# A change to a kernel

A Trainium2 kernel in raw Bass. Each change is traced through the code before it is run; then its result is given, and at the end why.

## The inputs

From the reference program:

~~~python
kernel_name = 'mk_xattn_seq_d1_seqx_r2_4a6faf'
~~~

The reference program's inputs, by name, type and shape:

~~~text
x: float32 [2, 2048, 512]
ctx_1024: float32 [2, 77, 512]
L0_xattn_enc_in_w: float32 [1536, 512]
L0_xattn_enc_in_b: float32 [1536]
L0_xattn_enc_out_w: float32 [512, 512]
L0_xattn_enc_out_b: float32 [512]
L0_xattn_enc_ff1_w: float32 [2048, 512]
L0_xattn_enc_ff1_b: float32 [2048]
L0_xattn_enc_ff2_w: float32 [512, 2048]
L0_xattn_enc_ff2_b: float32 [512]
L0_xattn_enc_n1_s: float32 [512]
L0_xattn_enc_n1_b: float32 [512]
L0_xattn_enc_n2_s: float32 [512]
L0_xattn_enc_n2_b: float32 [512]
L0_xattn_enc_rel: float32 [256, 16]
L0_xattn_dec_sa_in_w: float32 [1536, 512]
L0_xattn_dec_sa_in_b: float32 [1536]
L0_xattn_dec_sa_out_w: float32 [512, 512]
L0_xattn_dec_sa_out_b: float32 [512]
L0_xattn_dec_ca_in_w: float32 [1536, 512]
L0_xattn_dec_ca_in_b: float32 [1536]
L0_xattn_dec_ca_out_w: float32 [512, 512]
L0_xattn_dec_ca_out_b: float32 [512]
L0_xattn_dec_ff1_w: float32 [2048, 512]
L0_xattn_dec_ff1_b: float32 [2048]
L0_xattn_dec_ff2_w: float32 [512, 2048]
L0_xattn_dec_ff2_b: float32 [512]
L0_xattn_dec_n1_s: float32 [512]
L0_xattn_dec_n1_b: float32 [512]
L0_xattn_dec_n2_s: float32 [512]
L0_xattn_dec_n2_b: float32 [512]
L0_xattn_dec_n3_s: float32 [512]
L0_xattn_dec_n3_b: float32 [512]
L0_xattn_dec_rel_self: float32 [256, 16]
L0_xattn_dec_rel_cross: float32 [256, 16]
~~~

## The kernel

This version passes the check below. Parts that the changes do not touch are left out, as marked.

~~~python
from contextlib import ExitStack
import concourse.bass as bass
from concourse import mybir
F32 = mybir.dt.float32
F32R = mybir.dt.float32r
ALU = mybir.AluOpType
ACT = mybir.ActivationFunctionType
AX_X = mybir.AxisListType.X
P = 128
B, T, S, D, H, DFF = 2, 2048, 77, 512, 16, 2048
HD = D // H
KC = D // P
# ... lines 13 to 15 left out
NG = TOK // GW
GB = T // GW
TT = GW // P
HC = P // HD
NPAIR = H // 2
KB = T // P
SP = S + 1
VW = HD + 1
QK = 3 * HD + 1
SCALE = float(HD) ** -0.5
# ... lines 26 to 70 left out
def encoder(k, io, dr, ident, identr):
    nc = k.nc
    with k:
# ... lines 74 to 79 left out
        cols = k.sb("enc_cols", [P, io["enc_cols"].shape[1]])
        vrow = k.sb("enc_vrow", [S, 2, D])
        bias = k.sb("enc_bias", [S, HC, KC, S])
        G = k.sb("rel_rows", [H, 5, GL])
        far_sa = k.sb("rel_far_sa", [H, 1])
        far_ca = k.sb("rel_far_ca", [H, 1])
# ... lines 86 to 93 left out
        sc = k.sb("enc_sc", [S, H, S])
        mx = k.sb("enc_mx", [S, H])
        den = k.sb("enc_den", [S, H])
        rden = k.sb("enc_rden", [S, H])
        prT = k.sb("enc_prT", [S, HC, KC, S])
# ... lines 99 to 104 left out
        cv = k.sb("enc_cv", [S, B, H, VW])
# ... lines 106 to 123 left out
        def _(sp):
            sp.dma_start(xT[:], io["ctxT"]).then_inc(s["x"], 16)
            sp.dma_start(cols[:], io["enc_cols"]).then_inc(s["cols"], 16)
            sp.dma_start(G[:], io["rel_rows"]).then_inc(s["grow"], 16)
            sp.dma_start(wqkv[:], io["enc_wqkv"]).then_inc(s["wqkv"], 16)
            sp.dma_start(vrow[:], io["enc_vrow"].partition_broadcast(S)).then_inc(s["vrow"], 16)
            sp.dma_start(wo[:], io["enc_wo"]).then_inc(s["wo"], 16)
            sp.dma_start(wff1[:], io["enc_wff1"]).then_inc(s["wff1"], 16)
            sp.dma_start(wff2[:], io["enc_wff2"]).then_inc(s["wff2"], 16)
            sp.dma_start(wkv[:], io["enc_wkv"]).then_inc(s["wkv"], 16)
            sp.wait_ge(s["g"], 2)
            sp.dma_start(dr["rows"].ap(), G[:]).then_inc(s["gs"], 16)
            sp.wait_ge(s["gs"], 16)
            W = 5 * GL
            sp.dma_start(dr["en_B"].ap(), bass.AP(dr["rows"], 4 * GL + S - 1, [[W, H], [-1, S], [1, S]])).then_inc(s["gs"], 16)
            sp.wait_ge(s["gs"], 32)
            for j in range(HC):
                sp.dma_start(bias[:, j, :, :],
                             dr["en_B"].ap().rearrange("(c j) p k -> j p c k", j=HC)[j]).then_inc(s["bias"], 16)
            sp.dma_start(dr["sa_T"].ap(), bass.AP(dr["rows"], P - 1, [[W, H], [-1, P], [1, 2 * P]])).then_inc(s["gx"], 16)
            sp.dma_start(dr["sa_U"].ap(), bass.AP(dr["rows"], GL + P - 1, [[W, H], [-1, P], [1, 2 * P]])).then_inc(s["gx"], 16)
            sp.dma_start(dr["ca_T"].ap(), bass.AP(dr["rows"], 2 * GL + S - 1, [[W, H], [-1, S], [1, 2 * P]])).then_inc(s["gx"], 16)
            sp.dma_start(dr["ca_U"].ap(), bass.AP(dr["rows"], 3 * GL + 2 * P - 1, [[W, H], [-1, 2 * P], [1, S]])).then_inc(s["gx"], 16)
            sp.wait_ge(s["cl"], KC)
            for b in range(B):
                for hl, t in enumerate((ckh, ckl)):
                    sp.dma_start(dr["ck"].ap()[b, hl].rearrange("(c p) t -> p c t", p=P),
                                 raw(t[:, :, b * S:(b + 1) * S])).then_inc(s["out"], 16)
            sp.wait_ge(s["cv"], B)
            for b in range(B):
                sp.dma_start(dr["cv"].ap()[:, b].rearrange("a p e -> p a e"),
# ... lines 155 to 164 left out
        def _(pe):
# ... lines 166 to 174 left out
            for n, (kind, m) in enumerate(UNITS):
# ... lines 176 to 193 left out
                elif kind == "att":
# ... lines 195 to 197 left out
                    else:
                        pe.wait_ge(s["ptc"], HC * m)
                    for j in range(HC):
                        rows = slice(j * HD, (j + 1) * HD)
# ... lines 202 to 206 left out
                    for j in range(HC):
# ... lines 208 to 210 left out
                    pe.wait_ge(s["ptc"], HC * (m + 1))
                    pe.wait_ge(s["v"], B)
                    for j in range(HC):
                        for c in range(KC):
                            h = c * HC + j
                            last = pe.matmul(out[j * HD:(j + 1) * HD, c * S:(c + 1) * S],
                                             v[:, m, h * HD:(h + 1) * HD], prT[:, j, c, :], start=True, stop=True)
# ... lines 218 to 253 left out
        def _(dve):
            dve.memset(ones[:], 1.0 / D).then_inc(s["ones"], 1)
            dve.memset(cv[:, :, :, HD:VW], 1.0).then_inc(s["one"], 1)
# ... lines 257 to 268 left out
            for n, (kind, m) in enumerate(UNITS):
# ... lines 270 to 298 left out
                elif kind == "att":
                    dve.wait_ge(s["st"], m + 1)
                    dve.wait_ge(s["bias"], 16 * HC)
                    for j in range(HC):
                        dve.scalar_tensor_tensor(sc[:, j * KC:(j + 1) * KC, :], head[j][0:S, :, 0:S], SCALE,
                                                 bias[:, j, :, :], ALU.mult, ALU.add).then_inc(s["sc"], 1)
                    dve.wait_ge(s["sc"], HC * (m + 1))
                    dve.tensor_reduce(mx[:], sc[:], AX_X, ALU.max).then_inc(s["mx"], 1)
                    dve.wait_ge(s["mx"], m + 1)
                    dve.tensor_tensor(sc[:], sc[:], mx[:].unsqueeze(2).to_broadcast([S, H, S]),
# ... lines 309 to 314 left out
                    dve.tensor_tensor(sc[:], sc[:], rden[:].unsqueeze(2).to_broadcast([S, H, S]),
                                      ALU.mult).then_inc(s["nrm"], 1)
                    dve.wait_ge(s["pt"], m + 1)
                    for j in range(HC):
# ... lines 319 to 341 left out
                else:
                    ready(n)
                    dve.wait_ge(s["one"], 1)
                    dve.tensor_tensor(cv[:, m, :, 0:HD], out[0:S, :].rearrange("p (h d) -> p h d", h=H),
                                      vrow[:, 1, :].rearrange("p (h d) -> p h d", h=H), ALU.add).then_inc(s["cv"], 1)
# ... lines 347 to 363 left out
        self.ident, self.cols = ident, sb_cols
# ... lines 365 to 424 left out
    def pair(self, par, c, cols=slice(None)):
        return self.hi[:, par, c, cols], self.lo[:, par, c, cols]
class Step:
    def __init__(self, t, i, unroll=2, nbuf=2):
        self.t, self.i, self.unroll, self.nbuf = t, i, unroll, nbuf
    def __add__(self, k):
        return Step(self.t, self.i + k, self.unroll, self.nbuf)
    @property
    def n(self):
        return self.t * self.unroll + self.i
    def __rmul__(self, k):
        return self.t * (self.unroll * k) + self.i * k
    @property
    def par(self):
        return self.i % self.nbuf
    @property
    def uses(self):
        return self.t * (self.unroll // self.nbuf) + self.i // self.nbuf
    def cols(self, width):
        start = self.t * (self.unroll * width) + self.i * width
        return slice(start, start + width) if isinstance(start, int) else bass.ds(start, width)
def run(engine, count, slot, unroll=2, nbuf=2):
    for i in range(unroll):
        slot(Step(0, i, unroll, nbuf), unroll)
    with engine.Fori(1, count // unroll - 1) as t:
        for i in range(unroll):
            slot(Step(t, i, unroll, nbuf), unroll)
    for i in range(unroll):
        slot(Step(count // unroll - 1, i, unroll, nbuf), unroll - 1 - i)
def decoder_qkv(k, io, dr, ident):
    nc = k.nc
    NM = 2 * KC + TT
    with k:
        wh = k.sb("qkv_wh", [P, KC, 3 * D], F32R)
        wl = k.sb("qkv_wl", [P, KC, 3 * D], F32R)
        W = SplitWeights(k, "qkv_w", [(io["sa_wqkv"][:, c], wh[:, c, :], wl[:, c, :]) for c in range(KC)], 3 * D)
        lncols = k.sb("qkv_lncols", [P, 2, KC])
        bcol = k.sb("qkv_bcol", [P, 2 * KC])
# ... lines 463 to 467 left out
        norm = Norm(k, "ln1", lncols, ident)
# ... lines 469 to 471 left out
        def _(sp):
            def load_x(g):
                waits(sp, norm.s["normed"], TT * g - TT)
                sp.dma_start(x[:, g.par], io["x"][:, g.cols(TT), :]).then_inc(s[f"x{g.par}"], 16)
            load_x(Step(0, 0))
            sp.dma_start(lncols[:], io["ln1"]).then_inc(s["cols"], 16)
            sp.dma_start(bcol[:], io["sa_bqk"]).then_inc(s["cols"], 16)
            sp.dma_start(bvrow[:], io["sa_bv"].partition_broadcast(P)).then_inc(s["cols"], 16)
            for n in range(KC):
                W.load(sp, n)
            load_x(Step(0, 1))
            def slot(g, left):
                if left >= 2:
                    load_x(g + 2)
                for m in range(2 * KC):
                    sp.wait_ge(s["ev"], NM * g + m + 4)
                    c = m % KC
                    dst = dr["qk"][m // KC]
# ... lines 490 to 492 left out
                sp.dma_start(dr["v"][:, :, g.cols(TT), :].rearrange("a p k e -> p a k e"),
# ... lines 494 to 500 left out
        def _(pe):
            norm.start(pe)
            pe.sem_inc(s["ev"], 3)
            norm.transpose(pe, Step(0, 0))
# ... lines 505 to 521 left out
        def _(act):
            act.wait_ge(s["cols"], 48)
            norm.root(act, Step(0, 0))
            norm.scale(act, Step(0, 0), 0, (s["mm"], 0))
            def slot(g, left):
                if left:
                    norm.root(act, g + 1)
                for m in range(2 * KC):
# ... lines 530 to 533 left out
                    act.activation(qst[:, m % 4, 0, :], ring[m % 4][:], ACT.Identity,
                                   bias=bcol[:, m:m + 1]).then_inc(s["hi"], 1)
            run(act, NG, slot)
        @block.vector
        def _(dve):
            dve.memset(vst[:, :, :, :, :, HD:VW].rearrange("p a b c d e -> p (a b c d e)"), 1.0).then_inc(s["one"], 1)
            dve.wait_ge(s["x0"], 16)
            norm.normalise(dve, Step(0, 0), x[:, 0])
            for n in range(KC):
                W.split(dve, n)
            norm.low(dve, Step(0, 0), 0)
            dve.wait_ge(s["cols"], 48)
            dve.wait_ge(s["one"], 1)
            def slot(g, left):
# ... lines 548 to 550 left out
                for m in range(NM):
# ... lines 552 to 554 left out
                    if m < 2 * KC:
                        dve.wait_ge(s["hi"], 2 * KC * g + m + 1)
                        dve.scalar_tensor_tensor(qst[:, m % 4, 1, :], out[:], bcol[:, m:m + 1],
                                                 raw(qst[:, m % 4, 0, :]), ALU.add, ALU.subtract).then_inc(s["ev"], 1)
                    else:
# ... lines 560 to 563 left out
                        dve.tensor_tensor(vst[:, g.par, :, i, :, 0:HD], out[:].rearrange("p (a h d) -> p a h d", a=NPAIR, h=2),
# ... lines 565 to 619 left out
def attention(k, name, dr, ident, identr, causal, weights):
# ... lines 621 to 646 left out
    with k:
# ... lines 648 to 662 left out
        def place(n):
            return Step(n.t, n.i // B, n.unroll // B), n.i % B
        @block.sync
        def _(sp):
            def load(n):
# ... lines 668 to 670 left out
                q, kk = dr["qk"][0], dr["qk"][1] if causal else dr["ck"].ap()[b]
                rows = pair.cols(2 * HD)
                if causal:
                    heads = pair.cols(2)
                    sp.dma_start(raw(ub[to][:]), dr["sa_U"].ap()[heads].rearrange("h p j -> p h j")).then_inc(done, 16)
                for part_n, half in enumerate(halves):
# ... lines 677 to 680 left out
                    for part_, hl in enumerate((0, 0, 1)):
                        sp.dma_start(raw(qs[to][part_ * HD:(part_ + 1) * HD, :, half]),
                                     q[hl, rows, tok].rearrange("(h d) t -> d h t", d=HD)).then_inc(done, 16)
                    for part_, hl in enumerate((0, 1, 0)):
                        sp.dma_start(raw(ks[to][part_ * HD:(part_ + 1) * HD, :, cols]),
                                     kk[hl, rows, keys].rearrange("(h d) t -> d h t", d=HD)).then_inc(done, 16)
                heads = pair.cols(2)
                if causal:
                    sp.dma_start(vs[to][:].rearrange("p k h e -> p k (h e)"),
                                 dr["v"][pair.cols(1), :, b * KB:(b + 1) * KB, :].rearrange("a p k e -> (a p) k e"))\
                      .then_inc(done, 16)
                    sp.dma_start(tb[to][:], dr["sa_T"].ap()[heads].rearrange("h p j -> p h j")).then_inc(done, 16)
                else:
                    sp.dma_start(vs[to][:].rearrange("p k h e -> p k (h e)"),
                                 dr["cv"].ap()[pair.cols(1), b:b + 1].rearrange("a k p e -> (a p) k e")).then_inc(done, 16)
                    sp.dma_start(tb[to][:], dr["ca_T"].ap()[heads].rearrange("h p j -> p h j")).then_inc(done, 16)
                    for i in range(2):
                        sp.dma_start(raw(ub[to][:, i, :, 0:S]), dr["ca_U"].ap()[heads][i].rearrange("(a p) j -> p a j", p=P))\
                          .then_inc(done, 16)
            def store(n, g):
                pair, b = place(n)
                sp.wait_ge(s["out"], GB * n + g + 2)
                for h in range(2):
                    sp.dma_start(dr["o"][pair.cols(2)][h, :, b * T + g * GW:b * T + (g + 1) * GW],
                                 osb[64 * h:64 * h + VW, g % 2, :]).then_inc(s[f"st{g % 2}"], 16)
            for n in range(nbuf - 1):
                load(Step(0, n, unroll, nbuf))
            def row(n, half):
                sp.wait_ge(s["red"], NM * n + turns[half] + 2)
                for h in range(2):
                    sp.dma_start(raw(qs[n.par][3 * HD:QK, h, half * T // 2:(half + 1) * T // 2]),
                                 raw(neg[h * KB // 2:(h + 1) * KB // 2, half])).then_inc(s[f"row{half}"], 16)
            for n in range(ahead):
                row(Step(0, n, unroll, nbuf), 0)
                if n < ahead - 1:
                    row(Step(0, n, unroll, nbuf), 1)
# ... lines 717 to 740 left out
        def _(pe):
            for name_ in ("exp", "av", "out", "red"):
                pe.sem_inc(s[name_], 1)
            def max_step(n, a):
# ... lines 745 to 756 left out
                for c0, h, qb, k0, w, bias in mms:
                    last = pe.matmul(out[:, c0:c0 + w], qs[n.par][0:3 * HD, h, qb * P:(qb + 1) * P],
                                     ks[n.par][0:3 * HD, h, k0:k0 + w], start=True, stop=bias is None)
# ... lines 760 to 785 left out
            for n in range(ahead):
                for a in range(NM - (n == ahead - 1)):
                    max_step(Step(0, n, unroll, nbuf), a)
            scores(Step(0, 0, unroll, nbuf), 0)
# ... lines 790 to 816 left out
        def _(dve):
            for t in ks:
                dve.memset(raw(t[3 * HD:QK]), 1.0).then_inc(s["init"], 1)
            dve.memset(part[:], NEG).then_inc(s["init"], 1)
            if not causal:
                for t, u_ in zip(ks, ub):
                    dve.memset(raw(t[0:3 * HD, :, S:SP]), 0.0).then_inc(s["init"], 1)
                    dve.memset(raw(u_[:, :, :, S:SP]), 0.0).then_inc(s["init"], 1)
            for t in ov:
                dve.memset(t[:], 0.0).then_inc(s["init"], 1)
            for t in mp:
                dve.memset(t[:], 0.0).then_inc(s["init"], 1)
            dve.wait_ge(s["init"], inits)
            def reduce(n, a):
                _, red = msteps[a]
                dve.wait_ge(s["chunk"], NM * n + a + 1)
                if a in turns:
                    half = turns.index(a)
                    waits(dve, s[f"row{half}"], 32 * n)
                    dve.tensor_scalar(neg[:, half], mp[a % 2][0:KB, 0:P], -1.0, None, ALU.mult).then_inc(s["red"], 1)
                    return
                w, h, qb, chunk = red
                if a == 0:
                    waits(dve, s["max"], 2 * n)
                if causal:
                    dve.tensor_reduce(part[:, h, qb, chunk:chunk + 1], mp[a % 2][:, 0:w], AX_X, ALU.max)\
                       .then_inc(s["red"], 1)
                else:
                    dve.tensor_reduce(part[:, :, qb:qb + 2, 0], mp[a % 2][:].rearrange("p (h i k) -> p h i k", h=2, i=2)[:, :, :, 0:w],
                                      AX_X, ALU.max).then_inc(s["red"], 1)
                if a in last_of:
                    half = last_of.index(a)
                    dve.wait_ge(s["red"], NM * n + a + 2)
                    dve.tensor_reduce(rmax[:, half].rearrange("p (h b) -> p h b", h=2),
                                      part[:, :, half * KB // 2:(half + 1) * KB // 2, :], AX_X, ALU.max)\
                       .then_inc(s["max"], 1)
            def bias(n, u):
                _, _, _, w, t0 = units[u]
                if w:
                    dve.wait_ge(s["scores"], NU * n + u + 1)
                    tile = st[u % 2][0:KR, :, 0:w]
                    dve.tensor_tensor(tile, tile, tb[n.par][:, :, t0:t0 + w], ALU.add).then_inc(s["bias"], 1)
            def empty(n, u):
                if u in ends:
                    g = ends[u]
                    dve.wait_ge(s["av"], NU * n + u + 2)
                    waits(dve, s[f"st{g % 2}"], (32 * GB // 2) * n + 32 * (g // 2))
                    dve.tensor_copy(osb[:, g % 2, :], ov[g % 2][:]).then_inc(s["out"], 1)
            for n in range(ahead):
                for a in range(NM - (n == ahead - 1)):
                    reduce(Step(0, n, unroll, nbuf), a)
            bias(Step(0, 0, unroll, nbuf), 0)
            def slot(n, left):
                for u in range(NU):
                    if u + 1 < NU:
                        bias(n, u + 1)
                    elif left:
                        bias(n + 1, 0)
                    if u:
                        empty(n, u - 1)
                    for d, a in steps_at.get(u, ()):
                        if left >= d:
                            reduce(n + d, a)
                empty(n, NU - 1)
            run(dve, N, slot, unroll, nbuf)
def attention_out(k, name, io, dr, ident, w, src, dst, wq):
    nc = k.nc
    wo_h, wo_l = w
    with k:
        ot = k.sb(f"{name}o_ot", [P, 2, KC, GW])
        rb = k.sb(f"{name}o_rb", [P, 2, KC, GW])
        oh = k.sb(f"{name}o_oh", [P, 2, KC, GW], F32R)
        ol = k.sb(f"{name}o_ol", [P, 2, KC, GW], F32R)
        y = k.sb(f"{name}o_y", [P, 2, TT, D])
        sums = k.sb(f"{name}o_sums", [P, B * T * H // P])
        inv = k.sb(f"{name}o_inv", [P, B * T * H // P])
        brow = k.sb(f"{name}o_brow", [P, D])
        ops = [k.ps(f"{name}_ops{i}", [P, GW]) for i in range(4)]
        s = k.sems(f"{name}_out", "cols sums inv invst o0 o1 y0 y1 mul hi lo mm biased y st0 st1")
        if wq:
            lncols = k.sb(f"{name}o_lncols", [P, 2, KC])
            bcol = k.sb(f"{name}o_bcol", [P, KC])
            qst = k.sb(f"{name}o_qst", [P, 2, 2, GW], F32R)
            qps = [k.ps(f"{name}_qps{i}", [P, GW]) for i in range(2)]
            norm = Norm(k, f"{name}_ln", lncols, ident)
            sq = k.sems(f"{name}q", "mm hi ev held q0 q1")
        block = k.block()
        ncol = 48 if wq else 16
# ... lines 905 to 925 stand in the diff
            def load_y(g):
                waits(sp, s[f"st{g.par}"], 16 * g.uses)
# ... lines 928 to 936 stand in the diff
            store_y(Step(0, 0))
# ... lines 938 to 943 stand in the diff
                    load_y(g + 2)
                if wq:
                    for m in range(KC):
                        sp.wait_ge(sq["ev"], KC * g + m + 2)
                        sp.sem_inc(sq["held"], 1)
                        sp.dma_start(dr["qk"][0][:, m * P:(m + 1) * P, g.cols(GW)].rearrange("l p t -> p l t"),
                                     raw(qst[:, m % 2])).then_inc(sq[f"q{m % 2}"], 16)
            run(sp, NG, slot)
            for i in range(2):
                sp.wait_ge(s[f"st{i}"], 16 * NG // 2)
                if wq:
                    sp.wait_ge(sq[f"q{i}"], 16 * NG * KC // 2)
        @block.gpsimd
        def _(pool):
            pool.wait_ge(s["cols"], ncol)
            def slot(g, left):
                pool.wait_ge(s[f"y{g.par}"], 16 * g.uses + 16)
                for i in range(TT):
                    pool.tensor_tensor(y[:, g.par, i, :], y[:, g.par, i, :], brow[:], ALU.add).then_inc(s["biased"], 1)
            run(pool, NG, slot)
        @block.tensor
        def _(pe):
            if wq:
                norm.start(pe)
                pe.sem_inc(sq["ev"], 1)
            def project(g):
                waits(pe, s["y"], TT * g)
                for i in range(TT):
                    t = slice(i * P, (i + 1) * P)
                    if i == 0:
                        pe.wait_ge(s["lo"], KC * g + KC)
                    product(pe, ops[i][:], [((oh[:, g.par, c, t], ol[:, g.par, c, t]), (wo_h[:, c, :], wo_l[:, c, :]))
                                            for c in range(KC)]).then_inc(s["mm"], 1)
            project(Step(0, 0))
            if wq:
                norm.transpose(pe, Step(0, 0))
            def slot(g, left):
                if left:
                    project(g + 1)
                if wq:
                    norm.wait_ready(pe, g)
                    for m in range(KC):
                        waits(pe, sq["ev"], KC * g + m)
                        cols = slice(m * P, (m + 1) * P)
                        product(pe, qps[m % 2][:], [((wq[0][:, c, cols], wq[1][:, c, cols]), norm.pair(g.par, c))
                                                    for c in range(KC)]).then_inc(sq["mm"], 1)
                    if left:
                        norm.transpose(pe, g + 1)
# ... lines 992 to 998 stand in the diff
                    if c == 0:
                        waits(act, s["mm"], TT * g - TT)
# ... lines 1001 to 1006 stand in the diff
            def slot(g, left):
                if wq and left:
                    norm.root(act, g + 1)
                if wq:
                    for m in range(KC):
                        act.wait_ge(sq["mm"], KC * g + m + 1)
                        waits(act, sq[f"q{m % 2}"], 32 * g + 16 * (m // 2))
                        act.activation(qst[:, m % 2, 0, :], qps[m % 2][:], ACT.Identity,
                                       bias=bcol[:, m:m + 1]).then_inc(sq["hi"], 1)
                if left >= 2:
                    high(g + 2)
                if wq and left:
                    norm.scale(act, g + 1, 1 - g.par, (sq["mm"], KC * g))
            run(act, NG, slot)
        @block.vector
# ... lines 1022 to 1028 stand in the diff
                    dve.tensor_tensor(ot[:, g.par, c, :], ot[:, g.par, c, :], rb[:, g.par, c, :], ALU.mult)\
                       .then_inc(s["mul"], 1)
                for c in range(KC):
                    dve.wait_ge(s["hi"], KC * g + c + 1)
                    dve.tensor_tensor(ol[:, g.par, c, :], ot[:, g.par, c, :], raw(oh[:, g.par, c, :]), ALU.subtract)\
                       .then_inc(s["lo"], 1)
            def residual(g):
                for i in range(TT):
                    dve.wait_ge(s["mm"], TT * g + i + 1)
                    dve.wait_ge(s["biased"], TT * g + i + 1)
                    dve.tensor_tensor(y[:, g.par, i, :], ops[i][:], y[:, g.par, i, :], ALU.add).then_inc(s["y"], 1)
                if wq:
                    dve.wait_ge(s["y"], TT * g + TT)
                    norm.normalise(dve, g, y[:, g.par])
# ... lines 1043 to 1048 stand in the diff
                if left:
                    residual(g + 1)
                if wq:
                    for m in range(KC):
                        dve.wait_ge(sq["hi"], KC * g + m + 1)
                        dve.scalar_tensor_tensor(qst[:, m % 2, 1, :], qps[m % 2][:], bcol[:, m:m + 1],
                                                 raw(qst[:, m % 2, 0, :]), ALU.add, ALU.subtract).then_inc(sq["ev"], 1)
                if left >= 2:
                    divide(g + 2)
                if wq and left:
                    norm.low(dve, g + 1, 1 - g.par)
            run(dve, NG, slot)
def feed_forward(k, io, dr, ident, w1, w2, W2, src):
    nc = k.nc
    with k:
        lncols = k.sb("ff_lncols", [P, 2, KC])
        b1 = k.sb("ff_b1", [P, FC])
        b2 = k.sb("ff_b2", [P, D])
        y = k.sb("ff_y", [P, 2, TT, D])
        hf = k.sb("ff_hf", [P, 2, GW])
        hh = k.sb("ff_hh", [P, 2, GW], F32R)
        hl = k.sb("ff_hl", [P, 2, GW], F32R)
        fps = [k.ps(f"ff_f{i}", [P, GW]) for i in range(2)]
        ops = [k.ps(f"ff_o{i}", [P, D]) for i in range(4)]
        norm = Norm(k, "ff_ln", lncols, ident)
        s = k.sems("ff", "cols y0 y1 mm relu hi lo used biased y st0 st1")
        block = k.block()
        @block.sync
        def _(sp):
            def load_y(g):
                waits(sp, s[f"st{g.par}"], 16 * g.uses)
                sp.dma_start(y[:, g.par], src[:, g.cols(TT), :]).then_inc(s[f"y{g.par}"], 16)
            load_y(Step(0, 0))
            sp.dma_start(lncols[:], io["ln3"]).then_inc(s["cols"], 16)
            sp.dma_start(b1[:], io["ff_b1"]).then_inc(s["cols"], 16)
            sp.dma_start(b2[:], io["ff_b2"].partition_broadcast(P)).then_inc(s["cols"], 16)
            def slot(g, left):
                if left:
                    load_y(g + 1)
                sp.wait_ge(s["y"], TT * g + TT)
                sp.dma_start(io["out"][:, g.cols(TT), :], y[:, g.par]).then_inc(s[f"st{g.par}"], 16)
            run(sp, NG, slot)
            for i in range(2):
                sp.wait_ge(s[f"st{i}"], 16 * NG // 2)
        @block.gpsimd
        def _(pool):
            for n in range(len(W2.jobs)):
                W2.load(pool, n)
                if n:
                    W2.split(pool, n - 1)
            W2.split(pool, len(W2.jobs) - 1)
            pool.wait_ge(s["cols"], 48)
            def slot(g, left):
                pool.wait_ge(norm.s["normed"], TT * g + TT)
                for i in range(TT):
                    pool.tensor_tensor(y[:, g.par, i, :], y[:, g.par, i, :], b2[:], ALU.add).then_inc(s["biased"], 1)
            run(pool, NG, slot)
        @block.tensor
        def _(pe):
            norm.start(pe)
            for name in ("relu", "lo", "used"):
                pe.sem_inc(s[name], 1)
            def first(g, f):
                if f == 0:
                    norm.wait_ready(pe, g)
                waits(pe, s["relu"], FC * g + f)
                cols = slice(f * P, (f + 1) * P)
                product(pe, fps[f % 2][:], [((w1[0][:, c, cols], w1[1][:, c, cols]), norm.pair(g.par, c))
                                            for c in range(KC)]).then_inc(s["mm"], 1)
            def second(g, f):
                if f == 0:
                    waits(pe, s["y"], TT * g)
                pe.wait_ge(s["lo"], FC * g + f + 2)
                for i in range(TT):
                    t = slice(i * P, (i + 1) * P)
                    for n, (a, b) in enumerate(((hh, w2[0]), (hh, w2[1]), (hl, w2[0]))):
                        last = pe.matmul(ops[i][:], a[:, f % 2, t], b[:, f, :],
                                         start=(f == 0 and n == 0), stop=(f == FC - 1 and n == 2))
                last.then_inc(s["used"], 1)
            norm.transpose(pe, Step(0, 0))
            first(Step(0, 0), 0)
# ... lines 1130 to 1142 left out
        def _(act):
            act.wait_ge(s["cols"], 48)
            norm.root(act, Step(0, 0))
            norm.scale(act, Step(0, 0), 0, (s["mm"], 0))
# ... lines 1147 to 1160 left out
        def _(dve):
            dve.wait_ge(s["cols"], 48)
            dve.wait_ge(s["y0"], 16)
            norm.normalise(dve, Step(0, 0), y[:, 0])
            norm.low(dve, Step(0, 0), 0)
# ... lines 1166 to 1180 left out
def transformer(nc, io):
# ... lines 1182 to 1185 left out
    o = scratch("o", (H, VW, TOK))
    dr = {
        "rows": scratch("rows", (H, 5, GL)), "en_B": scratch("en_B", (H, S, S)),
        "sa_T": scratch("sa_T", (H, P, 2 * P)), "sa_U": scratch("sa_U", (H, P, 2 * P)),
        "ca_T": scratch("ca_T", (H, S, 2 * P)), "ca_U": scratch("ca_U", (H, 2 * P, S)),
        "ck": scratch("ck", (B, 2, D, S)), "cv": scratch("cv", (NPAIR, B, S, 2 * VW)),
        "qk": (q.ap(), kk.ap()), "v": scratch("v", (NPAIR, P, B * KB, 2 * VW)).ap(),
        "o": o.ap(), "inv": scratch("inv", (H, TOK)),
    }
    with k:
        ident = k.sb("ident", [P, P])
        identr = k.sb("identr", [P, P], F32R)
        encoder(k, io, dr, ident, identr)
        decoder_qkv(k, io, dr, ident)
        with k:
            wo = [k.sb(f"sa_wo{i}", [P, KC, D], F32R) for i in range(2)]
            wq = [k.sb(f"ca_wq{i}", [P, KC, D], F32R) for i in range(2)]
            split = SplitWeights(k, "out_w", [(io[n][:, c], w[0][:, c, :], w[1][:, c, :])
                                              for n, w in (("sa_wo", wo), ("ca_wq", wq)) for c in range(KC)], D)
            attention(k, "sa", dr, ident, identr, True, split)
            attention_out(k, "sa", io, dr, ident, wo, io["x"], y1.ap(), wq)
        with k:
            w1 = [k.sb(f"ff_w1_{i}", [P, KC, DFF], F32R) for i in range(2)]
            with k:
                wo = [k.sb(f"ca_wo{i}", [P, KC, D], F32R) for i in range(2)]
                jobs = [(io["ca_wo"][:, c], wo[0][:, c, :], wo[1][:, c, :]) for c in range(KC)]
                for c in range(KC):
                    for f in range(0, DFF, D):
                        jobs.append((io["ff_w1"][:, c, f:f + D], w1[0][:, c, f:f + D], w1[1][:, c, f:f + D]))
                split = SplitWeights(k, "ca_w", jobs, D)
                attention(k, "ca", dr, ident, identr, False, split)
                attention_out(k, "ca", io, dr, ident, wo, y1.ap(), y2.ap(), None)
            with k:
                w2 = [k.sb(f"ff_w2_{i}", [P, FC, D], F32R) for i in range(2)]
                jobs = [(io["ff_w2"][:, f, h:h + D // 2], w2[0][:, f, h:h + D // 2], w2[1][:, f, h:h + D // 2])
                        for f in range(FC) for h in range(0, D, D // 2)]
                split = SplitWeights(k, "ff_w", jobs, D // 2)
                feed_forward(k, io, dr, ident, w1, w2, split, y2.ap())
def kernel(**inputs):
# ... lines 1225 to 1238 left out
    rel = np.zeros((H, 5, GL), np.float32)
# ... lines 1240 to 1243 left out
    arrays = {
# ... lines 1245 to 1262 left out
        "ca_bq": column(ca_b[:D]),
# ... lines 1264 to 1274 left out
    io = {n: nc.dram_tensor(f"in_{n}", v.shape, mybir.dt.from_np(v.dtype), kind="ExternalInput").ap()
          for n, v in arrays.items()}
    io["out"] = nc.dram_tensor("out_y", (P, NG * TT, D), F32, kind="ExternalOutput").ap()
    transformer(nc, io)
    r = launch(nc, [{f"in_{n}": v for n, v in arrays.items()}], core_ids=[0])
    return r.results[0]["out_y"].transpose(1, 0, 2).reshape(B, T, D)
~~~

## The check

Each version is built for the chip and then run in the instruction-level simulator with its race detector on. The run must end, and the outputs must be finite and agree with the reference within bounds. A version can fail by a data race, a semaphore race, a deadlock, NaN or inf, wrong values, a read of memory that it has not written, or a refusal by the build. The simulator fills memory that was never written with NaN and refuses most reads of bytes that still belong to an earlier tile.

## Change 1, to the kernel above

~~~diff
--- before.py
+++ after.py
@@ -905,21 +905,15 @@
         @block.sync
         def _(sp):
             E = T * B // P * H
-            for h in range(H):
-                sp.dma_start(sums[h * P // H:(h + 1) * P // H],
-                             dr["o"][h, HD].rearrange("(e t) -> e t", t=E)).then_inc(s["sums"], 16)
-            sp.dma_start(brow[:], io[f"{name}_bo"].partition_broadcast(P)).then_inc(s["cols"], 16)
-            if wq:
-                sp.dma_start(lncols[:], io["ln2"]).then_inc(s["cols"], 16)
-                sp.dma_start(bcol[:], io["ca_bq"]).then_inc(s["cols"], 16)
-            sp.wait_ge(s["inv"], 1)
-            sp.dma_start(dr["inv"].ap().rearrange("h (e t) -> (h e) t", t=E), inv[:]).then_inc(s["invst"], 16)
-            sp.wait_ge(s["invst"], 16)
+            sp.dma_start(sums[:].rearrange("(h e) t -> h e t", h=H),
+                         dr["o"][:, HD, :].rearrange("h (e t) -> h e t", t=E)).then_inc(s["sums"], 16)
             def load_o(g):
                 waits(sp, s["lo"], KC * g - KC)
                 for j in range(HC):
                     sp.dma_start(ot[j * HD:(j + 1) * HD, g.par],
                                  dr["o"].rearrange("(c j) d t -> j d c t", j=HC)[j, 0:HD, :, g.cols(GW)]).then_inc(s[f"o{g.par}"], 16)
+            def load_inv(g):
+                for j in range(HC):
                     sp.dma_start(rb[j * HD:(j + 1) * HD, g.par],
                                  dr["inv"].ap().rearrange("(c j) t -> j c t", j=HC)[j, :, g.cols(GW)].partition_broadcast(HD))\
                       .then_inc(s[f"o{g.par}"], 16)
@@ -928,9 +922,19 @@
                 if wq:
                     waits(sp, norm.s["normed"], TT * g - TT)
                 sp.dma_start(y[:, g.par], src[:, g.cols(TT), :]).then_inc(s[f"y{g.par}"], 16)
+            load_o(Step(0, 0))
+            sp.dma_start(brow[:], io[f"{name}_bo"].partition_broadcast(P)).then_inc(s["cols"], 16)
+            if wq:
+                sp.dma_start(lncols[:], io["ln2"]).then_inc(s["cols"], 16)
+                sp.dma_start(bcol[:], io["ca_bq"]).then_inc(s["cols"], 16)
+            sp.wait_ge(s["inv"], 1)
+            sp.dma_start(dr["inv"].ap().rearrange("h (e t) -> (h e) t", t=E), inv[:]).then_inc(s["invst"], 16)
+            load_y(Step(0, 0))
+            load_o(Step(0, 1))
+            sp.wait_ge(s["invst"], 16)
             for g in range(2):
-                load_o(Step(0, g))
-                load_y(Step(0, g))
+                load_inv(Step(0, g))
+            load_y(Step(0, 1))
             def store_y(g):
                 sp.wait_ge(s["y"], TT * g + TT)
                 sp.dma_start(dst[:, g.cols(TT), :], y[:, g.par]).then_inc(s[f"st{g.par}"], 16)
@@ -938,6 +942,7 @@
             def slot(g, left):
                 if left >= 2:
                     load_o(g + 2)
+                    load_inv(g + 2)
                 if left >= 1:
                     store_y(g + 1)
                 if left >= 2:
@@ -992,7 +997,6 @@
             run(pe, NG, slot)
         @block.scalar
         def _(act):
-            act.wait_ge(s["cols"], ncol)
             def high(g):
                 for c in range(KC):
                     act.wait_ge(s["mul"], KC * g + c + 1)
@@ -1001,6 +1005,7 @@
                     act.activation(oh[:, g.par, c, :], ot[:, g.par, c, :], ACT.Copy).then_inc(s["hi"], 1)
             high(Step(0, 0))
             high(Step(0, 1))
+            act.wait_ge(s["cols"], ncol)
             if wq:
                 norm.root(act, Step(0, 0))
                 norm.scale(act, Step(0, 0), 0, (sq["mm"], 0))
@@ -1022,7 +1027,6 @@
         def _(dve):
             dve.wait_ge(s["sums"], 16 * H)
             dve.reciprocal(inv[:], sums[:]).then_inc(s["inv"], 1)
-            dve.wait_ge(s["cols"], ncol)
             def divide(g):
                 dve.wait_ge(s[f"o{g.par}"], 128 * g.uses + 128)
                 for c in range(KC):
@@ -1043,6 +1047,7 @@
             divide(Step(0, 0))
             divide(Step(0, 1))
             residual(Step(0, 0))
+            dve.wait_ge(s["cols"], ncol)
             if wq:
                 norm.low(dve, Step(0, 0), 0)
             def slot(g, left):
~~~

### Trace

1. Diff, hunk by hunk.
   - SP start: the loop of H loads into `sums` becomes one load of a split view. The `cols` loads, the `inv` wait and the `inv` store move down. `load_o` keeps the `ot` half, and a new `load_inv` takes the `rb` half.
   - SP prologue: new order is `load_o(0)`, the `cols` loads, the wait on `inv`, the `inv` store, `load_y(0)`, `load_o(1)`, the wait on `invst`, `load_inv(0)`, `load_inv(1)`, `load_y(1)`.
   - SP slot: `load_inv(g + 2)` follows `load_o(g + 2)`.
   - ACT: the `cols` wait moves from before `high` to after the two `high` calls.
   - DVE: the first `cols` wait is removed, and it is added again after `residual(Step(0, 0))`.

2. Shapes of the new `sums` load. E = T * B // P * H = 2048 * 2 // 128 * 16 = 512. `sums` is [P, B * T * H // P] = [128, 512]. The view `"(h e) t -> h e t", h=H` gives [16, 8, 512]. The source `dr["o"][:, HD, :]` is [16, 4096], and with t=512 it is [16, 8, 512]. The shapes and the element mapping agree with the old loop, where head h went to partitions 8h to 8h+7.

3. Is that SBUF view legal for a DMA? Its dim 0 steps 8 partitions and its dim 1 steps 1 partition. The Trainium skill states, in its DMA rules, that an SBUF-side pattern whose non-leading dim steps whole partitions builds and runs but mis-addresses on the chip, because the partition is taken from dim 0 only. That points to a wrong destination rather than a build refusal. The split is of two adjacent partition dims, so a builder might merge them again; the printed lines do not show this. The place remains a hazard, but it is not yet a failure on the page.

4. Count of `s["sums"]`. Before, `for h in range(H)` issued 16 loads, each `.then_inc(s["sums"], 16)`, for a total of 256. After, a single `dma_start` carries a single `.then_inc(s["sums"], 16)`, for a total of 16. The reader is the first line of the vector block, printed as unchanged context: `dve.wait_ge(s["sums"], 16 * H)`. With H = 16 from `B, T, S, D, H, DFF = 2, 2048, 77, 512, 16, 2048`, it waits for 256.

5. Can anything else raise `sums`? In `attention_out` the name occurs in the `k.sems` list, in this one load and in this one wait. The load lies outside `slot`, so `run` does not repeat it. The gpsimd, tensor and scalar blocks as printed increment `biased`, `mm`, `hi` and the `sq` and norm semaphores, never `sums`. The set is created per call with `f"{name}_out"`, so the `sa` call cannot be helped by the `ca` call, which comes later in the program anyway. The Trainium skill says that a DMA posts 16 in total to its semaphore, up to 16 engines each counting one and the sequencer filling in the rest; the shape of the transfer does not raise that to 256. The value stops at 16.

6. Following the stop in the first call, `sa`.
   - DVE stands at `sums >= 256` and never issues `dve.reciprocal(inv[:], sums[:]).then_inc(s["inv"], 1)`, so `inv` stays 0.
   - SP issues the `sums` load, the four loads of `load_o(0)` and three `cols` loads, then stands at `sp.wait_ge(s["inv"], 1)`.
   - ACT stands in `high(Step(0, 0))` at `mul >= 1`, which only `divide` on DVE raises.
   - PE stands in `project` at `lo >= 4`, also raised only by DVE.
   - Pool passes `cols >= 48`, then waits for `y0 >= 16`; `load_y(0)` comes after SP's `inv` wait, so it never arrives.

   All five engines are held, with no increment left in flight.

7. Remaining counts: the `o` semaphores. `divide` waits for `128 * g.uses + 128`. `load_o` gives HC = 4 loads of 16, which is 64, and `load_inv` gives 64 more, 128 per use. For g = 0 and g = 1, uses is 0 and the target 128 is met only when both halves have landed, so 64 from `load_o` alone cannot release it. A later g with uses 1 needs 256, and again the sum agrees. The split is consistent.

8. Is `rb` overwritten early in the slot? `load_inv(g + 2)` has no wait of its own. It is issued after `load_o(g + 2)`, which waits for `lo` up to KC * (g + 2) - KC = 4g + 4. Those increments come after the multiplications of group g that read `rb`, in program order with a `hi` wait between that depends on `mul`. SP issues in order, so the `rb` writes start after the readers are done. For g = 0 and 1 the bounds are -4 and 0, which are no constraint, and these are the first uses.

9. Is `dr["inv"]` read before it is stored? Both first `load_inv` calls come after `sp.wait_ge(s["invst"], 16)`, which carries the full count of the one store.

10. The moved `cols` waits. ACT `high` reads `ot` and writes `oh`, with no constants; `norm.root`, `norm.scale` and the `bcol` bias follow the moved wait. On DVE, `divide` reads `ot`, `rb` and `oh`, and `residual` reads `ops` and `y`, where `biased` comes from Pool behind Pool's own `cols` wait. That `biased` wait also orders `normalise` after `cols`. The body of `Norm` is left out, but the printed calls stay covered.

11. Weighing. The certain fault is the `sums` count, 16 supplied against 256 awaited, met on every schedule at the first DVE instruction of `attention_out` for `sa`. The split partition view could matter earlier if the build refused it, and the rule cited says that such a pattern builds. Any misplaced data from it would not reach an output, because the run does not get past this block. The forecast is a hang.

Verdict before the run: it deadlocks (chance of passing: 2 in 100).

### Result

The version was refused by the build.

~~~text
AssertionError: Cannot rearrange SBTensorHandle or PSumTensorHandle across different partitions
  line 1283, in kernel: transformer(nc, io)
  line 1211, in transformer: attention_out(k, "sa", io, dr, ident, wo, io["x"], y1.ap(), wq)
  line 905, in attention_out: @block.sync
  line 908, in _: sp.dma_start(sums[:].rearrange("(h e) t -> h e t", h=H),
~~~

## Trying a fix

The build stops at line 908, in the `sa` call made from line 1211: `sums[:].rearrange("(h e) t -> h e t", h=H)` splits the 128 partitions of an SBUF tile into 16 by 8, which the message forbids. Step 3 of the trace saw this view, but took it for a hazard only on the chip. Change 1 brought it in with the single load. Steps 4 to 6 hold as well: that load adds 16 to `sums`, while DVE waits for 16 * 16 = 256. A repair must supply destinations that only slice partitions, and 256 in all. Moving the split to the source does not serve: after `[:, HD, :]` consecutive heads lie VW * TOK elements apart, not 8 * 512 = TOK, so h and e do not merge into one step. One load per head, 8 partitions each, supplies both. The printed lines of the change hold no other such split.

~~~diff
--- before.py
+++ after.py
@@ -906,6 +906,7 @@
         def _(sp):
             E = T * B // P * H
-            sp.dma_start(sums[:].rearrange("(h e) t -> h e t", h=H),
-                         dr["o"][:, HD, :].rearrange("h (e t) -> h e t", t=E)).then_inc(s["sums"], 16)
+            for h in range(H):
+                sp.dma_start(sums[h * P // H:(h + 1) * P // H],
+                             dr["o"][h, HD].rearrange("(e t) -> e t", t=E)).then_inc(s["sums"], 16)
             def load_o(g):
                 waits(sp, s["lo"], KC * g - KC)
~~~

Each load now writes a plain partition slice, and sixteen of them bring `sums` to the awaited 256, so both the refusal and the deadlock behind it should go. The early `load_o`, the separate `load_inv` and the moved `cols` waits stay. Each `o` semaphore still gets 64 + 64 per use, and `invst` precedes the first `rb` loads. No tile is added. The remaining risk is an ordering in left-out lines, which seems small. Chance of passing: 92 in 100.

The patched version passed the check.

The pass bears out the slices and the count of 256 together; the patched version was not run on a chip. It cures the fault and keeps the reordering, but gives up the single load. "Moving the split to the source does not serve" is unproven: the source was already split, and a whole `sums[:]` holds the same 65,536 elements in order. Nor is 256 a "must": with one load, the DVE wait could ask for 16.

## Why change 1 failed

The deciding rule comes from the message: this builder refuses a `rearrange` that splits the partition dim of an SBUF tensor (the message names PSUM tensors too), at the moment the view is made. The Trainium skill's DMA rules describe the same kind of pattern as one that can be built and then reaches the wrong bytes on the chip; this builder stops it earlier. Before the change, the loop only sliced the partitions of `sums` and rearranged the DRAM side.

Behind the refusal stood a second fault, found by count and shown by no run: one DMA with `.then_inc(s["sums"], 16)` raises its semaphore by 16, so with that increment the wait has to ask for 16 times the number of loads issued. The old loop matched `16 * H` with H loads.

The trace in hindsight. Step 3 went wrong. It found the right line and the right property, that dim 1 of the view steps one partition, and then closed on "rather than a build refusal", taking the skill page's words about building as a statement about this builder's `rearrange` on an SBUF tensor. Step 11 leaned on the same words to rank the hang first, although a refusal precedes any run. The printed code gave a hint: other loads in `attention_out` that block partitions, such as `ot[j * HD:(j + 1) * HD, g.par]`, slice the SBUF side and rearrange only the DRAM side.

The hang of steps 4 to 6 is sound by count, and the patched version does not have it, since its loads again supply what the wait asks for; it was simply not the first failure. Step 11's "met on every schedule" is therefore false, because the version with change 1 has no program to schedule.

To carry over. When a change merges several partition-sliced DMAs into one, check first whether the SBUF operand's partition dim is being split by `rearrange`, which this builder refuses, and keep the split on the DRAM side. Then recount the completion semaphore, since one DMA with a `.then_inc` of 16 adds 16 where the loop added 16 per trip.
